# A change to a kernel

A Trainium2 kernel in raw Bass. Each change is traced through the code before it is run; then its result is given, and at the end why.

## The inputs

From the reference program:

~~~python
kernel_name = 'mk_xattn_ffn_d2_seqx_r4_0efcf5'
~~~

The reference program's inputs, by name, type and shape:

~~~text
x: float32 [4, 1024, 256]
ctx_512: float32 [4, 77, 128]
L0_xattn_Wq: float32 [256, 256]
L0_xattn_bq: float32 [256]
L0_xattn_Wk: float32 [128, 256]
L0_xattn_bk: float32 [256]
L0_xattn_Wv: float32 [128, 256]
L0_xattn_bv: float32 [256]
L0_xattn_Wo: float32 [256, 256]
L0_xattn_bo: float32 [256]
L0_ffn_wg: float32 [256, 8]
L0_ffn_w1: float32 [8, 256, 512]
L0_ffn_w3: float32 [8, 256, 512]
L0_ffn_w2: float32 [8, 512, 256]
L1_xattn_Wq: float32 [256, 256]
L1_xattn_Wkv: float32 [512, 128]
L1_xattn_Wo: float32 [256, 256]
L1_ffn_router_W: float32 [256, 15]
L1_ffn_router_b: float32 [15]
L1_ffn_sW1: float32 [256, 256]
L1_ffn_sb1: float32 [256]
L1_ffn_sW2: float32 [256, 256]
L1_ffn_sb2: float32 [256]
L1_ffn_eW1: float32 [15, 256, 256]
L1_ffn_eb1: float32 [15, 256]
L1_ffn_eW2: float32 [15, 256, 256]
L1_ffn_eb2: float32 [15, 256]
~~~

## The kernel

This version passes the check below. Parts that the changes do not touch are left out, as marked.

~~~python
from contextlib import ExitStack
from dataclasses import dataclass
from typing import Callable
import concourse.bass as bass
from concourse import mybir
ALU = mybir.AluOpType
ACT = mybir.ActivationFunctionType
F32 = mybir.dt.float32
F32R = mybir.dt.float32r
I32 = mybir.dt.int32
AX_X = mybir.AxisListType.X
P = 128
BATCH, SEQ, D = 4, 1024, 256
TOK = BATCH * SEQ
NT = TOK // P
GT = 4
GN = GT * P
NG = TOK // GN
GB = SEQ // GN
DC = D // P
KV, CTX = 77, 128
H, DH = 16, 16
HC = H // DC
# ... lines 24 to 33 left out
class Signal:
    def __init__(self, sem, events, by=1, after=None):
        self.sem, self.by, self.n = sem, by, 0
        self.events = list(events)
        start = after.last if after else 0
# ... lines 39 to 60 left out
def build(nc, A, out):
    ctx = ExitStack()
    def signal(name, events, by=1, after=None):
        sem = after.sem if after else ctx.enter_context(nc.semaphore("s_" + name))
        return Signal(sem, events, by, after)
    def landing(name, events, after=None):
        return signal(name, events, 16, after)
    def sb(stack, name, shape, dt=F32):
        return stack.enter_context(nc.sbuf_tensor(name, shape, dt))
# ... lines 70 to 75 left out
    with ctx:
        bank = [ctx.enter_context(nc.psum_tensor(f"bank{i}", [P, BANK], F32)) for i in range(8)]
# ... lines 78 to 80 left out
        head, pair = sb(ctx, "head", [P, HC]), sb(ctx, "pair", [P, 2])
# ... lines 82 to 91 left out
        PHASES = ("attn0", "gate", "swiglu", "attn1", "router")
        phase_end = ctx.enter_context(nc.semaphore("s_phase_end"))
        ln_stats = signal("ln_stats", grid(3, NG, 2 * GT))
        ln_var = signal("ln_var", grid(3, NG))
        ln_rstd = signal("ln_rstd", grid(3, NG))
        ln_out = []
        for q in range(4):
            ln_out.append(signal(f"ln_out{q}", grid(range(1 - q % 2, NG), GT), after=ln_out[q - 2] if q > 1 else None))
        ln_first = signal("ln_first", grid((0, 2), GT))
# ... lines 101 to 114 left out
        def ln_root(pool, q, g, t):
            rstd, b = t[2], g % 2
            pool.wait_ge(*ln_var(q, g))
            pool.tensor_tensor(rstd[:, b, 1, :], rstd[:, b, 0, :], neg_half[:, :], ALU.pow).then_inc(
                *ln_rstd.inc(q, g))
        def ln_apply(dve, q, g, t, xn, js, first=False):
            mv, rstd, b = t[1], t[2], g % 2
            dve.wait_ge(*ln_rstd(q, g))
            for j in js:
                dve.tensor_scalar(xn[:, j, :], x_sb[:, g * GT + j, :], mv[:, b, j, 0:1], rstd[:, b, 1, j:j + 1],
                                  ALU.subtract, ALU.mult).then_inc(
                    *(ln_first.inc(q, j) if first else ln_out[q].inc(g, j)))
        def end_of(eng, name):
            eng.drain().then_inc(phase_end, 1)
# ... lines 129 to 135 stand in the diff
        NPAIR, NCK = H // 2, H // 2 + DC
        REST = 2 * KV - P
        WIDTH = [32 * (j or 3) + REST for j in range(4)]
        START = [sum(WIDTH[j + 1:]) for j in range(4)]
        VAT = (0, 4, 5, 6)
        RING, VW = 17, DH + 1
        MASKS = ("ones", "pair1", "head_from", "head_to", "mask1", "mask_a", "mask_b", "rest1", "rest_from", "rest_to")
# ... lines 143 to 154 left out
        a_kaug_hi, a_kaug_lo = signal("a_kaug_hi", grid(2, DC, 4)), signal("a_kaug_lo", grid(2, DC, 4, 2))
        a_kaug_hi2, a_kaug_one = landing("a_kaug_hi2", grid(2)), signal("a_kaug_one", grid(2, BATCH))
        a_kleft = signal("a_kleft", grid(2, 4))
        a_v_p, a_v, a_vp = signal("a_v_p", grid(2, BATCH)), signal("a_v", grid(2, BATCH, 2)), signal(
# ... lines 159 to 165 left out
        a_max_p, a_nmax = signal("a_max_p", grid(2, NG, 4 * GT)), signal("a_nmax", grid(2, NG, 4 * GT))
        a_nmaxT_p, a_nmaxT = signal("a_nmaxT_p", grid(2, NG)), signal("a_nmaxT", grid(2, NG))
        a_s_p, a_prob = signal("a_s_p", grid(2, NG * NCK)), signal("a_prob", grid(2, NG * NCK))
        a_pv_p, a_recip, a_on = (signal("a_" + k, grid(2, NG, GT)) for k in ("pv_p", "recip", "on"))
        a_oT_p, a_oT_hi, a_oT_lo = (signal("a_oT_" + k, grid(2, NG, DC)) for k in ("p", "hi", "lo"))
        a_y_p, a_y, a_x = (signal("a_" + k, grid(2, NG, 2)) for k in ("y_p", "y", "x"))
        a_yb = signal("a_yb", grid(NG, 2))
# ... lines 173 to 178 stand in the diff
            with st:
                n = f"a{L}_"
                ln = ln_tiles(st, n)
                kaug = sb(st, n + "kaug", [P, NPAIR, BATCH, 2, KV], F32R)
                kleft = sb(st, n + "kleft", [P, DC, BATCH, sum(WIDTH)], F32R)
                kblk = [sb(st, n + f"kblk{i}", [P, DC, HC, KV], F32R) for i in range(2)]
                k_hi = sb(st, n + "k_hi", [P, DC, BATCH * KV], F32R)
# ... lines 186 to 196 left out
                q_hi, q_lo = sb(st, n + "q_hi", [P, DC, GN], F32R), sb(st, n + "q_lo", [P, DC, GN], F32R)
# ... lines 198 to 205 left out
            stage_q = late[:, 2 * D:4 * D].rearrange("p (c n) -> p c n", c=DC)
            stage_o = late[:, 4 * D:6 * D].rearrange("p (c n) -> p c n", c=DC)
            ctx_sb = late[0:KV, 6 * D:6 * D + BATCH * CTX].rearrange("p (b c) -> p b c", b=BATCH)
            ctxT = late[:, 8 * D:8 * D + BATCH * 2 * KV].rearrange("p (b i s) -> p b i s", b=BATCH, i=2)
            ctxl = late[:, 11 * D:11 * D + BATCH * P].rearrange("p (b s) -> p b s", b=BATCH)
            k_lo = oT_lo[:].rearrange("p c n -> p (c n)")[:, 0:DC * BATCH * KV].rearrange("p (c n) -> p c n", c=DC)
# ... lines 212 to 231 stand in the diff
                        m = matmul3(e, bank[1 - m_][:, :], wq_hi[:, c, ws], wq_lo[:, c, ws], xT_hi[:, c, :],
                                    xT_lo[:, c, :], c == 0, c == DC - 1)
                    m.then_inc(*a_q_p.inc(L, g, m_))
                def top(g, i):
                    m_, j, half = i // (2 * GT), i // 2 % GT, i % 2
                    b = g // GB
                    if i == 0:
                        e.wait_ge(*(a_kblk(L, b, DC - 1) if b else a_kblk0(L, DC - 1)))
# ... lines 240 to 258 stand in the diff
                    m.then_inc(*a_nmaxT_p.inc(L, g))
                def score(g, s):
                    k, b = g * NCK + s, g // GB
                    half = s // 5
                    u = (g * DC + half) % 3
                    w = bank[4 + k % 2]
# ... lines 265 to 278 left out
                        if k == 4:
                            e.wait_ge(*a_kleft(L, 3))
                        for j in (3, 2, 1, 0):
                            m = e.matmul(w[0:WIDTH[j], :], kleft[rows_, half, b, START[j]:START[j] + WIDTH[j]],
                                         qaug[u][rows_, j, :], start=(j == 3), stop=(j == 0))
                    m.then_inc(*a_s_p.inc(L, k))
# ... lines 285 to 292 stand in the diff
                def values(g, i):
                    j, half, r = i // NCK, i % NCK // 5, i % 5
                    w, b, ts = bank[6 + j % 2], g // GB, slice(j * P, (j + 1) * P)
                    if i % NCK == 0:
                        if j >= 2:
                            e.wait_ge(*a_on(L, g, j - 2))
                        elif g > 0:
# ... lines 300 to 319 left out
                def out_turn(g, c):
                    e.wait_ge(*a_on(L, g, GT - 1))
                    if g + 2 < NG:
                        e.wait_ge(*a_nmax(L, g + 2, 4 * GT - 2 + c))
                    elif g > 0:
# ... lines 325 to 330 left out
                def back(g, k):
# ... lines 332 to 339 left out
                    elif k == 12:
# ... lines 341 to 349 left out
                for b in range(BATCH):
                    m = e.transpose(bank[2][:, b * KV:(b + 1) * KV], ctx_sb[:, b, :], ident[0:KV, 0:KV])
                m.then_inc(*a_ctxT_p.inc(L))
                e.wait_ge(*a_in["wk"](L))
                e.wait_ge(*a_ctxT(L, 1))
                for m_ in range(DC):
                    e.matmul(bank[4 + m_][:, 0:BATCH * KV].rearrange("p (b s) -> p b s", b=BATCH),
                             wk[:, m_ * P:(m_ + 1) * P], ctxT[:, :, 0, :], start=True, stop=True).then_inc(
                        *a_k_p.inc(L, m_))
                for c in range(DC):
# ... lines 360 to 375 stand in the diff
                            route.pe_logits(e, g - 3, i // 2 - 2)
                        if g + 1 < NG:
                            top(g + 1, i)
# ... lines 379 to 385 stand in the diff
                            for k in range(at, at + 4):
                                back(g - 2, k)
                        if routed(g - 3):
                            if i == 2:
                                e.wait_ge(*(a_q_lo(L, g + 1, 1) if g + 1 < NG else a_nmaxT(L, NG - 1)))
                                route.pe_turn(e, g - 3, 0)
                            elif i == 4:
# ... lines 393 to 405 stand in the diff
                            out_turn(g - 1, c)
# ... lines 407 to 417 stand in the diff
                end_of(e, phase)
            def act(e):
                def apply(g, js):
                    e.wait_ge(*a_shift(g))
                    e.wait_ge(*a_xT_p(L, g - 1, DC - 1))
                    for j in js:
                        e.activation(xn[:, j, :], x_sb[:, g * GT + j, :], ACT.Identity, bias=shift[:, g % 2, j:j + 1],
                                     scale=ln[2][:, g % 2, 1, j:j + 1]).then_inc(*ln_out[q_ln].inc(g, j))
                def turned(g, c):
                    e.wait_ge(*a_xT_p(L, g, c))
                    if g > 0:
                        e.wait_ge(*a_q_p(L, g - 1, DC - 1))
                    e.activation(xT_hi[:, c, :], bank[c][:, :], ACT.Copy).then_inc(*a_xT_hi.inc(L, g, c))
                def query(g, m_):
                    e.wait_ge(*a_q_p(L, g, m_))
                    if g == 0 and biased:
                        e.wait_ge(*a_bias["bq"]())
                    if g > 0:
                        e.wait_ge(*a_qaug[((g - 1) * DC + m_) % 3](L, g - 1, m_, 11))
                        e.wait_ge(*a_max_p(L, g - 1, 4 * GT - 1))
                    e.activation(q_hi[:, m_, :], bank[1 - m_][:, :], ACT.Identity, bias=qb[:, m_:m_ + 1]).then_inc(
                        *a_q_hi.inc(L, g, m_))
# ... lines 440 to 462 left out
                ctxT_p = bank[2][:, 0:BATCH * KV].rearrange("p (b i s) -> p b i s", b=BATCH, i=1)
                e.wait_ge(*a_ctxT_p(L))
                e.activation(ctxT[:, :, :, :], ctxT_p.broadcast_to([P, BATCH, 2, KV]), ACT.Copy).then_inc(
                    *a_ctxT.inc(L, 0))
                e.wait_ge(*a_blank(L, "ctxl"))
                e.activation(ctxl.rearrange("p b (j s) -> p b j s", j=4)[:, :, :, 0:REST],
                             ctxT_p[:, :, :, KV - REST:].broadcast_to([P, BATCH, 4, REST]), ACT.Copy).then_inc(
# ... lines 470 to 476 left out
                for m_ in range(DC):
                    e.wait_ge(*a_k_p(L, m_))
                    e.activation(k_hi[:, m_, :], bank[4 + m_][:, 0:BATCH * KV], ACT.Identity,
# ... lines 480 to 482 left out
                def one_hot(b):
                    e.activation(kaug[96:96 + H, :, b, :, :],
                                 ident[96:96 + H, 96:96 + H].rearrange("p (r i o) -> p r i o", i=2, o=1).broadcast_to(
                                     [H, NPAIR, 2, KV]), ACT.Copy).then_inc(*a_kaug_one.inc(L, b))
# ... lines 487 to 494 left out
                for c in range(DC):
                    turned(0, c)
# ... lines 497 to 500 left out
                key_low(0, 1)
                for m_ in range(DC):
                    query(0, m_)
                for m_ in range(DC):
                    for r in range(4):
                        if (m_, r) not in ((0, 0), (0, 1)):
# ... lines 507 to 517 stand in the diff
                                apply(g + 2, (0, 1))
                            if g > 1:
# ... lines 520 to 526 stand in the diff
                                apply(g + 2, (2, 3))
                            if routed(g - 3):
                                route.act_turned(e, g - 3, 1)
                        if s == 1 and g > 1:
                            back(g - 2, 1)
                        if s == 2 and routed(g - 3):
                            route.act_exponent(e, g - 3)
                        if s in (2, 3) and g + 2 < NG:
                            turned(g + 2, s - 2)
                        if s == 5 and routed(g - 3):
                            route.act_behind(e, g - 3)
                        if s in (6, 8) and g + 2 < NG:
                            query(g + 2, s // 8)
# ... lines 540 to 546 left out
                end_of(e, phase)
            def dve(e):
                def turned(g, c):
                    e.wait_ge(*a_xT_hi(L, g, c))
                    e.tensor_tensor(xT_lo[:, c, :], bank[c][:, :], f(xT_hi[:, c, :]), ALU.subtract).then_inc(
                        *a_xT_lo.inc(L, g, c))
                def query(g, m_):
                    e.wait_ge(*a_q_hi(L, g, m_))
                    e.scalar_tensor_tensor(out=q_lo[:, m_, :], in0=bank[1 - m_][:, :], scalar=qb[:, m_:m_ + 1],
                                           in1=f(q_hi[:, m_, :]), op0=ALU.add, op1=ALU.subtract).then_inc(
                        *a_q_lo.inc(L, g, m_))
                def top(g, i):
                    m_, j, half = i // (2 * GT), i // 2 % GT, i % 2
                    h0 = m_ * HC + half * HC // 2
                    e.wait_ge(*a_max_p(L, g, i))
# ... lines 562 to 568 stand in the diff
                    if g > 0:
                        for m_ in range(DC):
                            e.wait_ge(*a_qmax[((g - 1) * DC + m_) % 3](L, g - 1, m_))
                    e.tensor_copy(nmaxT[:, :], bank[0][0:H, :]).then_inc(*a_nmaxT.inc(L, g))
                def make_values(b):
                    e.wait_ge(*a_v_p(L, b))
                    if b == 0 and biased:
# ... lines 576 to 578 left out
                    for i in range(2):
                        if biased:
                            e.tensor_tensor(vt[:, 2 * (b % 2) + i, :], bank[6 + i][:, 0:D], bvb[:], ALU.add).then_inc(
                                *a_v.inc(L, b, i))
                        else:
                            e.tensor_copy(vt[:, 2 * (b % 2) + i, :], bank[6 + i][:, 0:D]).then_inc(*a_v.inc(L, b, i))
# ... lines 585 to 602 left out
                def norm(g, part):
                    if part == 0:
                        e.wait_ge(*x_io[g]("load" if L == 0 else "reload"))
                        if g >= 3:
                            e.wait_ge(*ln_out[q_ln](g - 2, GT - 1))
                    ln_sums(e, q_ln, g, ln, range(2 * part, 2 * part + 2))
                    if part == 1:
                        ln_variance(e, q_ln, g, ln)
                        if L == 1 and g >= 3:
                            e.tensor_scalar(neg[:, g % 2, :], ln[1][:, g % 2, :, 0], -1.0, None, ALU.mult).then_inc(
                                *a_neg.inc(g))
                if not biased:
                    e.memset(qb[:], 0.0).then_inc(*a_nobias.inc("qb"))
                if L == 0:
                    e.wait_ge(*a_mask("rest_to"))
                    e.tensor_reduce(pair[:], head[:].rearrange("p (a i) -> p i a", i=2), AX_X, ALU.add).then_inc(
                        *a_pair.inc())
                for part in range(2):
                    norm(0, part)
                e.wait_ge(*a_wq_hi(L))
                e.tensor_tensor(wq_lo[:], stage_q, f(wq_hi[:]), ALU.subtract).then_inc(*a_wq_lo.inc(L))
                ln_apply(e, q_ln, 0, ln, xn, range(GT), first=True)
# ... lines 625 to 628 left out
                for m_ in range(DC):
                    e.wait_ge(*a_k_hi(L, m_))
                    e.scalar_tensor_tensor(out=k_lo[:, m_, :], in0=bank[4 + m_][:, 0:BATCH * KV],
                                           scalar=qb[:, DC + m_:DC + m_ + 1], in1=f(k_hi[:, m_, :]), op0=ALU.add,
                                           op1=ALU.subtract).then_inc(*a_k_lo.inc(L, m_))
                for c in range(DC):
                    turned(0, c)
                for m_ in range(DC):
                    e.tensor_tensor(
                        kblk[0][:, m_, :, :],
                        f(k_hi[:, m_, 0:KV]).rearrange("p (o s) -> p o s", o=1).broadcast_to([P, HC, KV]),
                        head[:].rearrange("p (h o) -> p h o", o=1).broadcast_to([P, HC, KV]),
                        ALU.mult).then_inc(*a_kblk0.inc(L, m_))
                for part in range(2):
                    norm(1, part)
                if biased:
# ... lines 645 to 660 stand in the diff
                        if g > 0 and i % 4 == 0 and i > 0:
                            normalise(g - 1, i // 4 - 1)
                        elif g == 0 and i % 4 == 3:
                            make_values(i // 4)
                        if g + 3 < NG and i in (1, 2):
                            norm(g + 3, i - 1)
                        if routed(g - 3):
                            if i == 6:
                                route.dve_logit(e, g - 3)
                            elif i == 9:
                                route.dve_sum(e, g - 3)
                                route.dve_top(e, g - 3, (0,))
                            elif i in (10, 11):
                                route.dve_top(e, g - 3, (i - 9,))
                            elif i == 13:
                                route.dve_top(e, g - 3, (3,))
                                route.dve_number(e, g - 3)
                            elif i == 14:
                                route.dve_count(e, g - 3)
                        if g + 2 < NG and i in (10, 11):
                            turned(g + 2, i - 10)
# ... lines 682 to 686 left out
                    if g + 1 < NG:
                        top_turned(g + 1)
                    if g + 2 < NG:
                        query(g + 2, 0)
# ... lines 691 to 697 left out
                    if g + 2 < NG:
                        query(g + 2, 1)
                end_of(e, phase)
            def pool(e):
                def normed(g):
                    ln_root(e, q_ln, g, ln)
                    if g > 0:
                        e.wait_ge(*a_xT_p(L, g - 1, DC - 1))
                    ln_apply(e, q_ln, g, ln, xn, range(GT))
                def scaled(g):
                    ln_root(e, q_ln, g, ln)
                    e.wait_ge(*ln_rstd(q_ln, g))
# ... lines 710 to 712 left out
                def key_block(b):
# ... lines 714 to 717 left out
                    for m_ in range(DC):
                        e.tensor_tensor(
                            kblk[b % 2][:, m_, :, :],
                            f(k_hi[:, m_, b * KV:(b + 1) * KV]).rearrange("p (o s) -> p o s", o=1).broadcast_to(
                                [P, HC, KV]),
                            head[:].rearrange("p (h o) -> p h o", o=1).broadcast_to([P, HC, KV]),
                            ALU.mult).then_inc(*a_kblk.inc(L, b, m_))
                def make_values(b):
                    dup = vt[:, 2 * (b % 2), :].rearrange("p (c r i d) -> p c r i d", r=4, i=2, d=DH)
                    left = vt[:, 2 * (b % 2) + 1, :].rearrange("p (c r i d) -> p c r i d", r=4, i=2, d=DH)
                    e.wait_ge(*a_v(L, b, 1))
# ... lines 729 to 743 left out
                if L == 0:
# ... lines 745 to 747 left out
                    e.affine_select(out=head[:], in_=head[:], compare_op=ALU.is_ge, fill=0.0, base=0,
                                    pattern=[[-DH, HC]], channel_multiplier=1).then_inc(*a_mask.inc("head_from"))
                    e.wait_ge(*a_mask("head_from"))
                    e.affine_select(out=head[:], in_=head[:], compare_op=ALU.is_ge, fill=0.0, base=DH - 1,
                                    pattern=[[DH, HC]], channel_multiplier=-1).then_inc(*a_mask.inc("head_to"))
                    e.memset(mask[:], 1.0).then_inc(*a_mask.inc("mask1"))
                    e.wait_ge(*a_mask("mask1"))
                    e.affine_select(out=mask[:, 0:1], in_=mask[:, 0:1], compare_op=ALU.is_ge, fill=0.0, base=KV - 1,
                                    pattern=[[0, 1]], channel_multiplier=-1).then_inc(*a_mask.inc("mask_a"))
                    e.affine_select(out=mask[:, 1:2], in_=mask[:, 1:2], compare_op=ALU.is_ge, fill=0.0, base=-KV,
# ... lines 758 to 760 left out
                    e.affine_select(out=rest[:], in_=rest[:], compare_op=ALU.is_ge, fill=0.0, base=0,
                                    pattern=[[-32, 4]], channel_multiplier=1).then_inc(*a_mask.inc("rest_from"))
                    e.wait_ge(*a_mask("rest_from"))
                    e.affine_select(out=rest[:], in_=rest[:], compare_op=ALU.is_ge, fill=0.0, base=REST - 1,
                                    pattern=[[32, 4]], channel_multiplier=-1).then_inc(*a_mask.inc("rest_to"))
                    e.wait_ge(*a_mask("rest_to"))
# ... lines 767 to 772 stand in the diff
                    ln_root(e, q_ln, 0, ln)
                if L == 0:
                    e.wait_ge(*a_pair())
                for m_ in range(DC):
                    e.wait_ge(*a_k_hi(L, m_))
# ... lines 778 to 784 stand in the diff
                                [32, 2, BATCH, KV]),
                            pair[q, :].rearrange("p (i o u) -> p i o u", o=1, u=1).broadcast_to([32, 2, BATCH, KV]),
                            ALU.mult).then_inc(*a_kaug_hi.inc(L, m_, r))
                e.wait_ge(*a_kaug_hi(L, DC - 1, 3))
                normed(1)
                e.wait_ge(*a_blank(L, "vl"))
# ... lines 791 to 801 left out
                for j in range(4):
                    e.tensor_copy(kleft[0:96 + H, :, :, START[j] + 32 * j:START[j] + 32 * j + REST],
                                  f(kaug[0:96 + H, :, :, 1, KV - REST:].rearrange("p (c r) b s -> p c r b s", r=4)[
# ... lines 805 to 826 left out
                def send(g, r, at):
                    for i in at:
                        if r + 1 < NG:
                            e.wait_ge(*a_nmax(L, r + 1, 5 * i // 4))
                        elif i > 1:
# ... lines 832 to 856 left out
                if L == 0:
                    end_of(e, phase)
                else:
                    after(e, phase)
            def sp(e):
                def load_x(g):
                    ts = slice(g * GT, (g + 1) * GT)
                    if L == 0:
                        e.dma_start(x_sb[:, ts, :], x_in[:, ts, :]).then_inc(*x_io[g].inc("load"))
                    else:
                        e.dma_start(x_sb[:, ts, :], rows(acc_d)[:, ts, :]).then_inc(*x_io[g].inc("reload"))
                def augment(g, m_):
# ... lines 869 to 873 left out
                    for r in range(4):
                        for i, (at, src) in enumerate(((0, q_hi), (32, q_hi), (64, q_lo))):
                            e.dma_start(f(qaug[u][at:at + 32, r, :]), f(src[32 * r:32 * r + 32, m_, :])).then_inc(
                                *a_qaug[u].inc(L, g, m_, 3 * r + i))
                def augment_max(g):
                    e.wait_ge(*a_nmaxT(L, g))
                    for m_ in range(DC):
                        u = (g * DC + m_) % 3
# ... lines 882 to 893 stand in the diff
                    e.dma_start(qb[:, DC:2 * DC], A["L0_xattn_bk"]).then_inc(*a_bias["bk"].inc())
                load_x(1)
                load_x(2)
                e.dma_start(wv, wv_d).then_inc(*a_in["wv"].inc(L))
                e.dma_start(stage_o, wo_d.rearrange("(c p) n -> p c n", p=P)).then_inc(*a_in["wo"].inc(L))
                if biased:
# ... lines 900 to 903 left out
                for g in range(3, NG):
                    load_x(g)
# ... lines 906 to 910 left out
                e.wait_ge(*a_kaug_hi(L, DC - 1, 3))
# ... lines 912 to 922 left out
                end_of(e, phase)
# ... lines 924 to 937 left out
        g_sel_p = signal("g_sel_p", [("turn",)] + grid(("count",), BITS)
                         + [("tot",), ("tot2",), ("score",), ("slot",)])
        def expert_choice(phase, score, slot, stage, wts):
# ... lines 941 to 963 left out
            def pe(e):
                def turn(g):
                    e.wait_ge(*ln_out[1](g, GT - 1))
                    for c in range(DC):
                        i = 2 * g + c
                        if i >= 3:
                            e.wait_ge(*g_xT((i - 3) // 2, (i - 3) % 2))
                        for j in range(GT):
                            m = e.transpose(bank[i % 3][:, j * P:(j + 1) * P],
                                            xn[:, g * GT + j, c * P:(c + 1) * P], ident[:, :])
                        m.then_inc(*g_xT_p.inc(g, c))
# ... lines 975 to 984 left out
                for g in range(NG):
                    turn(g)
# ... lines 987 to 993 left out
                m.then_inc(*g_sel_p.inc("turn"))
# ... lines 995 to 1009 left out
                end_of(e, phase)
            def act(e):
# ... lines 1012 to 1024 left out
                end_of(e, phase)
            def dve(e):
                def norm(g, part):
                    if part == 0:
                        ln_sums(e, 1, g, ln, range(GT))
                        ln_variance(e, 1, g, ln)
                    else:
                        ln_apply(e, 1, g, ln, xn[:, g * GT:(g + 1) * GT, :], range(GT))
                norm(0, 0)
                for g in range(NG):
                    if g + 1 < NG:
                        norm(g + 1, 0)
                    norm(g, 1)
                lgv = logits[:, 0:NT * E0].rearrange("p (t e) -> p t e", e=E0)
                e.wait_ge(*g_logit_p(NG - 1, GT - 1))
                e.tensor_reduce(red[:, 0, :], lgv, AX_X, ALU.max).then_inc(*g_soft.inc("max"))
# ... lines 1041 to 1043 left out
                e.tensor_reduce(red[:, 1, :], lg[:], AX_X, ALU.add).then_inc(*g_soft.inc("sum"))
# ... lines 1045 to 1051 left out
                e.wait_ge(*g_sel_p("turn"))
# ... lines 1053 to 1107 left out
                end_of(e, phase)
            def pool(e):
# ... lines 1110 to 1125 left out
                end_of(e, phase)
            def sp(e):
# ... lines 1128 to 1133 left out
                for g in range(NG):
                    ts = slice(g * GT, (g + 1) * GT)
                    e.wait_ge(*ln_out[1](g, GT - 1))
                    e.dma_start(rows(xn_d)[:, ts, :], xn[:, ts, :]).then_inc(*g_xn.inc(g))
                end_of(e, phase)
# ... lines 1139 to 1150 left out
        s_gather = [landing(f"s_gather{i}", grid(range(i, NB0, 3), GT)) for i in range(3)]
        s_stage = [landing(f"s_stage{k}", grid(E0)) for k in range(3)]
        s_w_hi, s_w_lo = signal("s_w_hi", grid(E0, 3)), signal("s_w_lo", grid(E0, 3))
        s_xs = signal("s_xs", grid(NB0, GT))
        s_xT_p, s_xT_hi, s_xT_lo = (signal("s_xT_" + k, grid(NB0, DC)) for k in ("p", "hi", "lo"))
        s_h_p = signal("s_h_p", grid(NB0, HCH, 2))
        s_silu, s_h32, s_h_hi, s_h_lo = (signal("s_" + k, grid(NB0, HCH)) for k in ("silu", "h32", "h_hi", "h_lo"))
        s_y_p, s_y = signal("s_y_p", grid(NB0, GT)), signal("s_y", grid(NB0, GT))
# ... lines 1159 to 1168 left out
        def experts_swiglu(phase, st, score, slot, stage, wts):
# ... lines 1170 to 1199 left out
            def piece(i, s):
                return [i // NBE * HCH + s] if i < NB0 and i % NBE == 0 else []
            def pe(e):
# ... lines 1203 to 1215 left out
                def turn(i, c):
                    if i > 0:
                        e.wait_ge(*s_xT_lo(i - 1, c))
                    e.wait_ge(*s_xs(i, GT - 1))
                    for j in range(GT):
                        m = e.transpose(bank[c][:, j * P:(j + 1) * P], xs[:, j, c * P:(c + 1) * P], ident[:, :])
                    m.then_inc(*s_xT_p.inc(i, c))
# ... lines 1223 to 1236 left out
                def output(i, j):
# ... lines 1238 to 1242 left out
                    elif i > 0:
# ... lines 1244 to 1253 left out
                for c in range(DC):
                    turn(0, c)
                for i in range(NB0 + 1):
                    for s in range(HCH):
                        if s in (1, 2) and i + 1 < NB0:
                            turn(i + 1, s - 1)
                        if i < NB0:
# ... lines 1261 to 1263 left out
                        for x, at in listing(i, s):
                            if 2 <= at < 6:
                                list_part(x, (at - 2) * LT)
                            elif at == 7:
                                list_turn(x)
                end_of(e, phase)
            def act(e):
# ... lines 1271 to 1285 left out
                def turned(i, c):
                    e.wait_ge(*s_xT_p(i, c))
                    if i >= 2:
                        e.wait_ge(*s_h_p(i - 2, HCH - 1, 1))
                    e.activation(xT[i % 2][0][:, c, :], bank[c][:, :], ACT.Copy).then_inc(*s_xT_hi.inc(i, c))
                def hidden(i, m_):
# ... lines 1292 to 1296 left out
                    if m_ == 0 and i + 1 < NB0:
# ... lines 1298 to 1302 left out
                def output(i, j):
                    e.wait_ge(*s_y_p(i, j))
                    if i >= 2:
                        e.wait_ge(*y0_added[i % 2](i - 2, GT - 1))
# ... lines 1307 to 1313 left out
                for c in range(DC):
                    turned(0, c)
                for i in range(NB0 + 1):
                    for s in range(HCH):
                        if s in (1, 2) and i + 1 < NB0:
                            turned(i + 1, s - 1)
                        if i < NB0:
# ... lines 1321 to 1327 left out
                end_of(e, phase)
            def dve(e):
# ... lines 1330 to 1363 left out
                def list_step(x, at):
                    if at == 0:
                        list_payload(x)
                    elif at < 5:
                        list_rows(x, (at - 1) * LT)
                    elif at == 6:
                        list_copy(x)
                    elif at == 7:
# ... lines 1372 to 1376 left out
                def turned(i, c):
                    e.wait_ge(*s_xT_hi(i, c))
                    e.tensor_tensor(xT[i % 2][1][:, c, :], bank[c][:, :], f(xT[i % 2][0][:, c, :]),
                                    ALU.subtract).then_inc(*s_xT_lo.inc(i, c))
# ... lines 1381 to 1405 left out
                for c in range(DC):
                    turned(0, c)
                for i in range(NB0 + 1):
                    for s in range(HCH):
                        if s in (1, 2) and i + 1 < NB0:
                            turned(i + 1, s - 1)
                        if i < NB0:
# ... lines 1413 to 1419 left out
                end_of(e, phase)
            def pool(e):
# ... lines 1422 to 1434 left out
                def scatter(i):
# ... lines 1436 to 1439 left out
                    if half == 0 and x > 0:
                        for k in (i - 2, i - 1):
                            e.wait_ge(*y0_added[k % 2](k, GT - 1))
                    for j in range(GT):
                        at = half * GT + j
                        e.wait_ge(*s_y(i, j))
                        e.indirect_dma_start(
                            out=acc_d, out_offset=bass.IndirectOffsetOnAxis(ap=ids[:, x, at:at + 1], axis=0),
                            in_=y_sb[i % 2][:, j, :], in_offset=None, compute_op=ALU.add).then_inc(
                            *y0_added[i % 2].inc(i, j))
# ... lines 1450 to 1452 left out
                       allow_small_or_imprecise_dtypes=True).then_inc(*s_iota.inc("tok"))
                gather(0)
                gather(1)
                for i in range(NB0 + 1):
                    if i + 2 < NB0:
                        gather(i + 2)
# ... lines 1459 to 1465 stand in the diff
                    src = A[f"L1_ffn_eW{half + 1}"][x] if x < E1 else A[f"L1_ffn_sW{half + 1}"]
                    e.dma_start(raw[k % 2][:], src.rearrange("(c p) n -> p c n", p=P)).then_inc(*p_raw[k % 2].inc(k))
                def store(k):
                    e.wait_ge(*p_lo(k))
                    for i, half in enumerate((half_hi, half_lo)):
                        e.dma_start(f(split_d[i][:, k * 2 * D:(k + 1) * 2 * D]),
# ... lines 1472 to 1485 left out
                end_of(e, phase)
# ... lines 1487 to 1516 left out
        class Route:
            def __init__(self, st, rstd, shift):
                n = "rt_"
                self.rstd, self.shift = rstd, shift
                self.logits = bank[2][:, HC // 2 * KV:HC // 2 * KV + GT * E1]
# ... lines 1522 to 1537 left out
            def pe_turn(self, e, g, half):
                w = bank[0]
                e.wait_ge(*ln_out[3](g, GT - 1))
                if half:
                    e.wait_ge(*r_x32(g, 0))
                elif g > 0:
# ... lines 1544 to 1549 left out
            def pe_logits(self, e, g, half):
# ... lines 1551 to 1553 left out
                elif half == 0:
# ... lines 1555 to 1572 left out
            def act_apply(self, e, g):
# ... lines 1574 to 1576 left out
                for j in range(GT):
                    t = g * GT + j
                    e.activation(self.rec[ROW_AT[g]][:, j, 0:D], x_sb[:, t, :], ACT.Identity, bias=self.shift[:, t:t + 1],
                                 scale=self.rstd[:, t:t + 1]).then_inc(*ln_out[3].inc(g, j))
# ... lines 1581 to 1611 left out
            def dve_logit(self, e, g):
# ... lines 1613 to 1620 left out
                e.tensor_reduce(red[:, 0, :], pr[:], AX_X, ALU.max).then_inc(*r_top.inc(g, "max"))
                e.wait_ge(*r_top(g, "max"))
                e.tensor_tensor(pr[:], pr[:], self.over_e(red[:, 0, :]), ALU.subtract).then_inc(*r_top.inc(g, "diff"))
            def dve_sum(self, e, g):
                e.wait_ge(*r_exp(g))
                e.tensor_reduce(self.red[:, 1, :], self.pr[:], AX_X, ALU.add).then_inc(*r_top.inc(g, "sum"))
# ... lines 1627 to 1650 left out
            def dve_count(self, e, g):
                count = self.count
                e.wait_ge(*r_top(g, "chosen"))
                e.tensor_reduce(self.sel[:], self.chosen[:].rearrange("p t k e -> p t e k"), AX_X, ALU.add).then_inc(
# ... lines 1655 to 1666 left out
            def dve_place(self, e, g):
# ... lines 1668 to 1675 left out
                e.tensor_reduce(self.slot_f[:], self.chosen[:], AX_X, ALU.add).then_inc(*r_top.inc(g, "slot_f"))
# ... lines 1677 to 1717 left out
        def router(phase, keep, room, braw, blo, row_expert, row_n, blank, per, per_i, end_i):
# ... lines 1719 to 1722 left out
            def pe(e):
# ... lines 1724 to 1732 left out
                end_of(e, phase)
# ... lines 1734 to 1736 left out
            def act(e):
# ... lines 1738 to 1748 left out
                end_of(e, phase)
            def dve(e):
# ... lines 1751 to 1797 left out
                e.tensor_reduce(expert_f[:], past, AX_X, ALU.add).then_inc(*r_block.inc("expert"))
# ... lines 1799 to 1802 left out
                e.tensor_reduce(blkf[:, 0, :], past, AX_X, ALU.add).then_inc(*r_block.inc("row"))
# ... lines 1804 to 1815 left out
                end_of(e, phase)
            def pool(e):
# ... lines 1818 to 1830 left out
                after(e, phase)
            def sp(e):
# ... lines 1833 to 1853 left out
                end_of(e, phase)
            return Phase(pe, act, dve, pool, sp)
        b_load = [landing(f"b_load{i}", grid(range(i, NU, XG), CB), a) for i, a in enumerate(a_qmax + [g_xn])]
        b_xT_p, b_xT_hi, b_xT_lo = (signal("b_xT_" + k, grid(NU), after=a) for k, a in (
            ("p", s_xT_p), ("hi", s_xT_hi), ("lo", s_xT_lo)))
        b_h_p, b_h32 = signal("b_h_p", grid(NU), after=s_h_p), signal("b_h32", grid(NU), after=s_h32)
        b_hT_p, b_hT_hi, b_hT_lo = (signal("b_hT_" + k, grid(NU), after=a) for k, a in (
            ("p", s_silu), ("hi", s_h_hi), ("lo", s_h_lo)))
        b_id = signal("b_id", grid(NU, CB + 2), after=s_xs)
        b_y_p, b_y = signal("b_y_p", grid(NU), after=s_y_p), signal("b_y", grid(NU), after=s_y)
        b_stored = [landing(f"b_stored{i}", grid(range(i, NU, YB), CB), s_gather[i]) for i in range(YB)]
        f_xn = signal("f_xn", grid(NG), after=ln_out[3])
        f_xT_p = signal("f_xT_p", grid(NG, DC), after=r_xT_p)
        f_x_hi, f_x_lo = signal("f_x_hi", grid(NG, DC), after=r_x32), signal("f_x_lo", grid(NG, DC))
        f_h_p, f_h_hi, f_h_lo = (signal("f_" + k, grid(NG, N2)) for k in ("h_p", "h_hi", "h_lo"))
        f_y_p, f_sum = signal("f_y_p", grid(NG, 2)), signal("f_sum", grid(NG, 2 + TOP))
        class Shared:
# ... lines 1871 to 1873 left out
            def turn(self, e, g):
                e.wait_ge(*f_xn(g))
                for c in range(DC):
                    e.wait_ge(*(f_x_lo(g - 1, c) if g else b_xT_lo(NU - 1)))
                    for j in range(GT):
                        m = e.transpose(bank[c][:, j * P:(j + 1) * P], self.xn[:, j, c * P:(c + 1) * P], ident[:, :])
                    m.then_inc(*f_xT_p.inc(g, c))
# ... lines 1881 to 1899 left out
            def turned(self, e, g):
                for c in range(DC):
                    e.wait_ge(*f_xT_p(g, c))
                    e.activation(self.x[g % 2][0][c], bank[c][:, :], ACT.Copy).then_inc(*f_x_hi.inc(g, c))
# ... lines 1904 to 1930 left out
        def experts_relu(keep, xg, xT, h32, hT, y_sb, own, place, ids, xn):
# ... lines 1932 to 1936 left out
            def pe(e):
                expert = {}
                def turn(w, src):
                    for c in range(2):
                        for j in range(CB):
                            m = e.transpose(w[:, (c * CB + j) * P:(c * CB + j + 1) * P], src[:, j, c * P:(c + 1) * P],
                                            ident[:, :])
                    return m
# ... lines 1945 to 1958 left out
                def turn_x(i):
# ... lines 1960 to 1962 left out
                    turn(bank[i % 2], xg[i % XG]).then_inc(*b_xT_p.inc(i))
# ... lines 1964 to 1968 left out
                def turn_h(i):
# ... lines 1970 to 1972 left out
                    turn(bank[4 + i % 2], h32[i % 2]).then_inc(*b_hT_p.inc(i))
# ... lines 1974 to 1981 left out
                for s in range(-3, NU):
# ... lines 1983 to 1988 left out
                    if s == NU - 2:
                        first.turn(e, 0)
# ... lines 1991 to 1993 left out
            def act(e):
                for s in range(-3, NU):
# ... lines 1996 to 2016 left out
                    if s == NU - 2:
                        first.turned(e, 0)
# ... lines 2019 to 2029 left out
                    elif s == NU - 2:
                        first.apply(e, 1)
                first.act_hidden(e, 0)
            def dve(e):
# ... lines 2034 to 2036 left out
                def destination(i):
# ... lines 2038 to 2050 left out
                    e.tensor_reduce(to[:], own[:], AX_X, ALU.add).then_inc(*b_id.inc(i, CB))
# ... lines 2052 to 2090 left out
        def shared(keep, xn, x0, h0, results):
# ... lines 2092 to 2098 left out
            def pe(e):
# ... lines 2100 to 2113 left out
                steps.turn(e, 1)
                for g in range(NG):
                    if g + 1 < NG:
                        steps.hidden(e, g + 1)
                    if g + 2 < NG:
                        steps.turn(e, g + 2)
                    output(g)
            def act(e):
                steps.turned(e, 1)
                steps.apply(e, 2)
                for g in range(1, NG):
                    steps.act_hidden(e, g)
                    if g + 1 < NG:
                        steps.turned(e, g + 1)
# ... lines 2128 to 2165 left out
        with ExitStack() as st:
# ... lines 2167 to 2171 left out
            swiglu = experts_swiglu("swiglu", st, score, slot, stage, wts)
# ... lines 2173 to 2190 left out
        def _(eng):
            attn0.sp(eng)
            gate.sp(eng)
            swiglu.sp(eng)
# ... lines 2195 to 2199 left out
        def _(eng):
            attn0.pool(eng)
            gate.pool(eng)
            swiglu.pool(eng)
# ... lines 2204 to 2208 left out
        def _(eng):
            attn0.act(eng)
            gate.act(eng)
            swiglu.act(eng)
# ... lines 2213 to 2217 left out
        def _(eng):
            attn0.dve(eng)
            gate.dve(eng)
            swiglu.dve(eng)
# ... lines 2222 to 2226 left out
        def _(eng):
            attn0.pe(eng)
            gate.pe(eng)
            swiglu.pe(eng)
# ... lines 2231 to 2258 left out
~~~

## The check

Each version is built for the chip and then run in the instruction-level simulator with its race detector on. The run must end, and the outputs must be finite and agree with the reference within bounds. A version can fail by a data race, a semaphore race, a deadlock, NaN or inf, wrong values, a read of memory that it has not written, or a refusal by the build. The simulator fills memory that was never written with NaN and refuses most reads of bytes that still belong to an earlier tile.

## Change 1, to the kernel above

~~~diff
--- before.py
+++ after.py
@@ -129,7 +129,10 @@
             after(eng, name)
         def after(eng, name):
             at = PHASES.index(name)
-            eng.wait_ge(phase_end, 5 * (at + 1) - max(0, at - 2))
+            eng.wait_ge(phase_end, 5 * (at + 1) - max(0, at - 1))
+            if name == "swiglu":
+                eng.wait_ge(*y0_added[0](NB0 - 2, GT - 1))
+                eng.wait_ge(*y0_added[1](NB0 - 1, GT - 1))
         NBE = CAP // GN
         NB0 = E0 * NBE
         y0_added = [landing(f"y0_added{i}", grid(range(i, NB0, 2), GT)) for i in range(2)]
@@ -173,6 +176,8 @@
         a_neg, a_shift = (signal("a_" + k, grid(range(3, NG))) for k in ("neg", "shift"))
         def attention(L, phase, wq_d, wk_d, wv_d, wo_d, biased):
             q_ln = 2 * L
+            def top_bank(g, i):
+                return bank[(2, 3, 6, 7)[i % 4]] if g == 0 else bank[2 + i % 2]
             def routed(g):
                 return L == 1 and g >= 0
             st = ExitStack()
@@ -212,20 +217,20 @@
             vt = on
             def pe(e):
                 def turn(g, c):
-                    if g == 1 and c == 0:
-                        e.wait_ge(*a_nmaxT(L, 0))
                     if g > 0:
                         e.wait_ge(*a_q_lo(L, g - 1, 1 - c))
+                        e.wait_ge(*ln_out[q_ln](g, GT - 1))
                     if g >= 4 and c == 1:
                         e.wait_ge(*a_y(L, g - 4, 1))
-                    e.wait_ge(*(ln_out[q_ln](g, GT - 1) if g else ln_first(q_ln, GT - 1)))
                     for j in range(GT):
+                        if g == 0 and c == 0:
+                            e.wait_ge(*ln_first(q_ln, j))
                         m = e.transpose(bank[c][:, j * P:(j + 1) * P], xn[:, j, c * P:(c + 1) * P], ident[:, :])
                     m.then_inc(*a_xT_p.inc(L, g, c))
                 def query(g, m_):
                     e.wait_ge(*a_xT_lo(L, g, DC - 1))
                     e.wait_ge(*a_wq_lo(L))
-                    if m_ == 1 and g > 1:
+                    if m_ == 1 and g > 0:
                         e.wait_ge(*a_nmaxT(L, g - 1))
                     ws = slice(m_ * P, (m_ + 1) * P)
                     for c in range(DC):
@@ -240,19 +245,22 @@
                     e.wait_ge(*a_q_lo(L, g, m_))
                     if i == 8 and routed(g - 4):
                         e.wait_ge(*r_top(g - 4, "logit"))
+                    elif g == 0:
+                        if i >= 4:
+                            e.wait_ge(*a_nmax(L, 0, i - 4))
                     elif i >= 2:
                         e.wait_ge(*a_nmax(L, g, i - 2))
                     elif g >= 3:
                         e.wait_ge(*a_oT_lo(L, g - 3, i))
-                    elif g > 0:
+                    else:
                         e.wait_ge(*a_nmax(L, g - 1, 4 * GT - 2 + i))
                     hs = slice(half * HC // 2, (half + 1) * HC // 2)
-                    e.matmul(bank[2 + i % 2][:, 0:HC // 2 * KV], q_hi[:, m_, j * P:(j + 1) * P],
+                    e.matmul(top_bank(g, i)[:, 0:HC // 2 * KV], q_hi[:, m_, j * P:(j + 1) * P],
                              kblk[b % 2][:, m_, hs, :].rearrange("p h s -> p (h s)"), start=True,
                              stop=True).then_inc(*a_max_p.inc(L, g, i))
                 def top_turn(g):
                     e.wait_ge(*a_nmax(L, g, 4 * GT - 1))
-                    if 0 < g < NG - 1:
+                    if g < NG - 1:
                         e.wait_ge(*a_xT_lo(L, g + 1, 0))
                     for j in range(GT):
                         m = e.transpose(bank[0][0:H, j * P:(j + 1) * P], nmax[:, j, :], ident[:, :])
@@ -285,8 +293,7 @@
                 def make_values(b):
                     e.wait_ge(*a_in["wv"](L))
                     e.wait_ge(*a_ctxT(L, 1))
-                    if b > 0:
-                        e.wait_ge(*a_v(L, b - 1, 1))
+                    e.wait_ge(*(a_v(L, b - 1, 1) if b else a_nmax(L, 0, 4 * GT - 1)))
                     e.matmul(bank[6][:, 0:D], ctxT[:, b, :, :].rearrange("p i s -> p (i s)")[:, 0:P], wv, start=True,
                              stop=True)
                     e.matmul(bank[7][:, 0:D], ctxl[:, b, :], wv, start=True, stop=True).then_inc(*a_v_p.inc(L, b))
@@ -360,16 +367,9 @@
                     turn(0, c)
                 for m_ in range(DC):
                     query(0, m_)
-                for i in range(4 * GT):
-                    top(0, i)
-                top_turn(0)
-                for c in range(DC):
-                    turn(1, c)
-                for m_ in range(DC):
-                    query(1, m_)
-                for g in range(NG + 1):
+                for g in range(-1, NG + 1):
                     for i in range(4 * GT):
-                        if i in range(3, 14, 2) and g < NG:
+                        if i in range(3, 14, 2) and 0 <= g < NG:
                             score(g, i // 2 - 1)
                         if routed(g - 3) and i in (4, 6):
                             e.wait_ge(*(a_nmax(L, g + 1, i - 2) if g + 1 < NG else a_oT_lo(L, g - 2, 0)))
@@ -379,7 +379,7 @@
                         if g > 0:
                             for k in range(i * NCK * GT // (4 * GT), (i + 1) * NCK * GT // (4 * GT)):
                                 values(g - 1, k)
-                        elif i % 4 == 3:
+                        elif g == 0 and i % 4 == 3:
                             make_values(i // 4)
                         if g > 1 and i in (0, 1, 2, 4, 5, 6):
                             at = (0, 4, 8, 8, 12, 16, 20)[i]
@@ -393,13 +393,13 @@
                                 route.pe_turn(e, g - 3, 1)
                         if g + 2 < NG and i in (8, 9):
                             turn(g + 2, i - 8)
-                    if g < NG:
+                    if 0 <= g < NG:
                         score(g, 6)
                     if g + 2 < NG:
                         query(g + 2, 0)
                     if g + 1 < NG:
                         top_turn(g + 1)
-                    if g < NG:
+                    if 0 <= g < NG:
                         score(g, 7)
                     if g > 0:
                         for c in range(DC):
@@ -407,11 +407,11 @@
                     if routed(g - 3):
                         e.wait_ge(*a_on(L, g - 1, 2))
                         route.pe_ranks(e, g - 3)
-                    if g < NG:
+                    if 0 <= g < NG:
                         score(g, 8)
                     if g + 2 < NG:
                         query(g + 2, 1)
-                    if g < NG:
+                    if 0 <= g < NG:
                         score(g, 9)
                 for k in range(24):
                     back(NG - 1, k)
@@ -507,11 +507,7 @@
                             key_low(m_, r)
                 one_hot(2)
                 one_hot(3)
-                for c in range(DC):
-                    turned(1, c)
-                for m_ in range(DC):
-                    query(1, m_)
-                for g in range(NG + 1):
+                for g in range(-1, NG + 1):
                     for s in range(NCK):
                         if s == 0:
                             if L == 1 and 3 <= g + 2 < NG:
@@ -520,7 +516,7 @@
                                 back(g - 2, 0)
                             if routed(g - 3):
                                 route.act_turned(e, g - 3, 0)
-                        if g < NG:
+                        if 0 <= g < NG:
                             exp(g, s)
                         if s == 0:
                             if L == 1 and 3 <= g + 2 < NG:
@@ -562,7 +558,7 @@
                     if i == 0 and g > 0:
                         e.wait_ge(*a_nmaxT_p(L, g - 1))
                     e.tensor_reduce(nmax[:, j, h0:h0 + HC // 2],
-                                    bank[2 + i % 2][:, 0:HC // 2 * KV].rearrange("p (h s) -> p h s", s=KV), AX_X,
+                                    top_bank(g, i)[:, 0:HC // 2 * KV].rearrange("p (h s) -> p h s", s=KV), AX_X,
                                     ALU.max, negate=True).then_inc(*a_nmax.inc(L, g, i))
                 def top_turned(g):
                     e.wait_ge(*a_nmaxT_p(L, g))
@@ -645,16 +641,7 @@
                     e.wait_ge(*a_bias["bq"]())
                 for m_ in range(DC):
                     query(0, m_)
-                for i in range(4 * GT):
-                    top(0, i)
-                    if i in (8, 9):
-                        norm(2, i - 8)
-                top_turned(0)
-                for c in range(DC):
-                    turned(1, c)
-                for m_ in range(DC):
-                    query(1, m_)
-                for g in range(NG + 1):
+                for g in range(-1, NG + 1):
                     for i in range(4 * GT):
                         if g + 1 < NG:
                             top(g + 1, i)
@@ -767,6 +754,7 @@
                 e.memset(f(kleft[:]), 0.0).then_inc(*a_blank.inc(L, "kleft"))
                 if L == 1:
                     ln_root(e, q_ln, 0, ln)
+                    e.wait_ge(*ln_first(q_ln, GT - 1))
                 e.memset(vp[:], 0.0).then_inc(*a_blank.inc(L, "vp"))
                 e.memset(vl[:], 0.0).then_inc(*a_blank.inc(L, "vl"))
                 if L == 0:
@@ -778,7 +766,7 @@
                     for r in range(4):
                         q = slice(32 * r, 32 * r + 32)
                         i = 4 * m_ + r
-                        e.wait_ge(*(a_kaug_hi(L, (i - 1) // 4, (i - 1) % 4) if i else ln_rstd(q_ln, 0)))
+                        e.wait_ge(*(a_kaug_hi(L, (i - 1) // 4, (i - 1) % 4) if i else ln_first(q_ln, GT - 1)))
                         e.tensor_tensor(
                             kaug[0:32, m_ * 4 + r, :, :, :].rearrange("p b i s -> p i b s"),
                             f(k_hi[q, m_, :]).rearrange("p (o b s) -> p o b s", o=1, b=BATCH).broadcast_to(
@@ -882,12 +870,9 @@
                         e.dma_start(f(qaug[u][96:96 + H, :, :]),
                                     f(nmaxT[:, :]).rearrange("p (o t) -> p o t", o=1).broadcast_to([H, 4, GN])
                                     ).then_inc(*a_qmax[u].inc(L, g, m_))
-                if L == 1:
-                    e.wait_ge(*y0_added[0](NB0 - 2, GT - 1))
-                    e.wait_ge(*y0_added[1](NB0 - 1, GT - 1))
+                load_x(0)
                 e.dma_start(ctx_sb[:, :, :], A["ctx_512"].rearrange("b s c -> s b c")).then_inc(*a_in["ctx"].inc(L))
                 e.dma_start(wk, wk_d).then_inc(*a_in["wk"].inc(L))
-                load_x(0)
                 e.dma_start(stage_q, wq_d.rearrange("(c p) n -> p c n", p=P)).then_inc(*a_in["wq"].inc(L))
                 if biased:
                     e.dma_start(qb[:, 0:DC], A["L0_xattn_bq"]).then_inc(*a_bias["bq"].inc())
@@ -1459,7 +1444,7 @@
                     if i > 1:
                         scatter(i - 2)
                 scatter(NB0 - 1)
-                end_of(e, phase)
+                after(e, phase)
             def sp(e):
                 def fetch(k):
                     x, half = divmod(k, 2)
~~~

### Trace

1. Hunks in order.
 - `after`: the count term changes from `at - 2` to `at - 1`. The name "swiglu" adds two `y0_added` waits on every engine.
 - `top_bank`: banks 2, 3, 6, 7 for g = 0, else 2 and 3.
 - PE `turn`: drops the `a_nmaxT(L, 0)` wait, takes `ln_first` per j. PE `query`: `g > 1` becomes `g > 0`.
 - PE `top` and `top_turn`: new waits and banks. `make_values(0)` waits for `a_nmax(L, 0, 15)`.
 - PE, ACT, DVE: the group-0 prelude is folded into `range(-1, NG + 1)` with guards.
 - Pool: `ln_first` waits before `vp` (L = 1) and before `kaug`.
 - SP: `load_x(0)` first, its `y0_added` waits gone.
 - Pool swiglu: `after` in place of `end_of`.

2. Phase counts. The engines' increments are now attn0 5, gate 5, swiglu 4 (no Pool), attn1 4 (Pool takes `after` when L = 1), router 4. Running totals: 5, 10, 14, 18, 22. The formula gives 5, 10, 15-1 = 14, 20-2 = 18, 25-3 = 22. All agree. Can another increment stand in for one of the 14? No engine reaches the drain of attn1 before it has itself passed 14, and Pool adds nothing in between. The count is unambiguous.

3. What did Pool's drain protect? Pool's printed swiglu work is an iota, gathers and scatters. Gathers land under `s_gather` and are consumed before `s_xs`. Scatters read `y_sb` and `ids` by DMA and add into `acc_d`. Now every engine waits `y0_added[0](NB0 - 2, GT - 1)` and `y0_added[1](NB0 - 1, GT - 1)`, the last event of each signal. The Trainium skill's page on DMA says only the full count proves landing, and these are the full counts. `load_x(0)` for L = 1 reads `acc_d` after them, in SP's queue order. Closed. The lines 1422 to 1434 are left out; nothing printed shows other Pool work there.

4. SP order. For L = 0 `load_x(0)` writes x_sb, `ctx_sb` lies in `late`, and each transfer has its own signal. Moving the first load forward breaks no order.

5. PE at g = -1, NG = 8. No score; `routed(-4)` is false; `top(0, i)` for i = 0..15; `turn(1, 0)` at i = 8 and `turn(1, 1)` at i = 9; then `query(1, 0)`, `top_turn(0)`, `query(1, 1)`. `make_values` is guarded by `elif g == 0`, otherwise it would have run twice. No `out_turn`, since `g > 0` fails.

6. Banks of `top(0, i)`. i = 0..3 write banks 2, 3, 6, 7 with no bank wait. Bank 2 held the ctx transposes; PE has already waited `a_ctxT(L, 1)`, whose ACT copy comes after `a_ctxT(L, 0)`. Banks 3, 6 and 7 have no printed earlier user in the phase, and the phase before ended behind drains. From i = 4, `a_nmax(L, 0, i - 4)` is exactly the last reader of the same bank: i = 6 uses bank 6, last used at i = 2. DVE reads `top_bank(g, i)`, the same function. Each output is 4*77 = 308 fp32, within 512.

7. Handover of those banks. `top(1, 0)` falls to the `else`: `a_nmax(L, 0, 14)`; `top(1, 1)` waits for 15. Bank 2 was last used at i = 12, bank 3 at i = 13, both earlier on DVE. Banks 6 and 7 were last used at i = 14 and 15, and `make_values(0)` waits for `a_nmax(L, 0, 15)` before writing them. Dropping to the two-bank form is sound. For g = 2 the same `else` waits for `a_nmax(L, 1, 14 + i)`; g >= 3 keeps the `a_oT_lo` wait.

8. Banks 0 and 1. `query(0, 1)` used bank 0, `query(0, 0)` bank 1. `turn(1, 0)` waits `a_q_lo(L, 0, 1)`, `turn(1, 1)` waits `a_q_lo(L, 0, 0)`; both imply the ACT read. Could the lost `a_nmaxT(L, 0)` wait expose bank 0? `top_turn(0)` is now later than `turn(1, 0)` and waits `a_xT_lo(L, 1, 0)` because the condition became `g < NG - 1`. `query(1, 0)` writes bank 1 after `a_xT_lo(L, 1, 1)`. `query(1, 1)` writes bank 0 after `a_nmaxT(L, 0)`, supplied by `g > 0`. The next `turn(2, 0)` waits `a_q_lo(L, 1, 1)`, hence after all of these.

9. First transposes. `turn(0, 0)` waits `ln_first(q_ln, j)` for each j before reading `xn[:, j, :]`; `turn(0, 1)` follows in the same queue after j = 3 was met. For g = 1 the `ln_out[q_ln](1, 3)` wait is kept. Pool's `normed(1)` overwrites xn only after `a_xT_p(L, 0, 1)`.

10. SBUF reuse on ACT. At g = -1, s = 2, 3 give `turned(1, 0)`, `turned(1, 1)`; s = 6, 8 give `query(1, 0)`, `query(1, 1)` since 6 // 8 = 0 and 8 // 8 = 1. `xT_hi` is overwritten after `a_q_p(L, 0, 1)`. `q_hi` is overwritten after `a_qaug(..., 11)` for that half and `a_max_p(L, 0, 15)`. The DMA reads of `q_lo` are behind the same `a_qaug` wait, and DVE's `query(1, m)` follows `a_q_hi`. `exp` is guarded; `back` and `apply` need g > 1 or g + 2 >= 3. Lines 540 to 546 are left out.

11. DVE at g = -1. `top(0, i)`; `norm(2, 0)`, `norm(2, 1)` at i = 1, 2 replace those once at i = 8, 9; `turned(1, 0)`, `turned(1, 1)` at i = 10, 11; then `top_turned(0)`, `query(1, 0)`, `query(1, 1)`. Each `.inc` still comes once in event order: norm groups 0, 1, 2, then 3 at g = 0. Is the b = 0 statistics slot free for group 2? Its readers are DVE's own `ln_variance(0)` and `ln_apply(0)` and Pool's `ln_root(0)`. PE's waits on `ln_first` and DVE's own `top(0, 0)` wait on `a_max_p` put the completion of `ln_apply(0)` before `norm(2, 0)` at i = 1. Lines 682 to 686 and 691 to 697 are left out.

12. Deadlock in the folded loop. DVE at i = 10 needs `xT_hi(1, 0)`, which needs PE's `turn(1, 0)` after `top(0, 8)`. That top needs `nmax(0, 4)`, already issued by DVE. `turn(1, 0)` also needs Pool's `normed(1)`, which needs `norm(1)` (before the DVE loop), `a_xT_p(0, 1)` and the kaug chain. PE's `top_turn(0)` needs `a_xT_lo(1, 0)`, issued by DVE at i = 10, and `nmax(0, 15)`, issued at i = 15; DVE's later `top(0, 11..15)` needs only PE tops issued before `top_turn`. PE's `query(1, 1)` needs `nmaxT(0)`: DVE performs `top_turned(0)` before its `query(1, 0)`. ACT's `query(1, 0)` needs PE's `query(1, 0)`, which does not wait for ACT beyond `turned`. No cycle.

13. Pool's new waits. `ln_first(q_ln, 3)` needs DVE's `ln_apply(0)`, which needs `a_wq_hi` and `ln_rstd(0)`. For L = 1, `ln_root` stands directly before the wait. For L = 0, `ln_root(e, q_ln, 0, ln)` is issued before the kaug loop, and the mask work DVE waits on (`rest_to`) is earlier still. DVE issues the pair reduction ahead of `norm(0)`, so `a_pair` is no obstacle. ACT's `key_low` waits hold back no work that feeds `ln_first`, as far as printed. The old `ln_rstd` wait is implied by `ln_first`. No cycle appears.

14. Weighing. Counts, banks, buffers and queue orders all close. The riskiest new access is the use of banks 6 and 7 by `top(0, i)` ahead of `make_values(0)`; the `a_nmax(L, 0, 4 * GT - 1)` wait closes it. The second is Pool's missing phase increment, closed by the 14 and by both final `y0_added` waits. What remains is the unseen code run at g = -1. The forecast is that the version passes.

Verdict before the run: it passes the check (chance of passing: 88 in 100).

### Result

The version passed the check. It also gave the right result on a Trainium2 chip.

## Why change 1 passed

A near version failed with a semaphore race:

~~~text
SemaphoreRace: Pool (I-3432) increments semaphore 109:s_phase_end from 14 to 15 and is not ordered after SP (I-523)'s wait for it >= 14, which can be met by DVE (I-9251) (incremented it to 12), PE (I-15670) (incremented it to 13), Activation (I-5881) (incremented it to 14) and also by PE (I-15670) (incremented it to 13), Activation (I-5881) (incremented it to 14) and this update: on hardware the wait may pass after either.
~~~

From that version to this one:

~~~diff
--- before.py
+++ after.py
@@ -1445,5 +1445,5 @@
                         scatter(i - 2)
                 scatter(NB0 - 1)
-                end_of(e, phase)
+                after(e, phase)
             def sp(e):
                 def fetch(k):
~~~

The change lowers the shared threshold to `5 * (at + 1) - max(0, at - 1)`, so after swiglu (`at` = 2) every engine waits for 14. That is exact only if four engines increment in that phase. Counts: attn0 5, gate 5, swiglu 4, giving 14. The line that keeps it right is Pool's `after(e, phase)`, which waits without incrementing.

The near version kept `end_of(e, phase)` there, with the same threshold. Pool's drain then made a fifth swiglu increment, 15 in all. The message shows this: DVE to 12, PE to 13, Activation to 14, Pool from 14 to 15, while SP waits for 14. It also names a second set that can meet the wait: PE, Activation and Pool, without DVE. The rule, that a wait must not be satisfiable by different increments, comes from the message and the check.

Without a Pool increment, its scatters into `acc_d` are covered by the two `y0_added` waits that `after` makes for "swiglu" on every engine. The Trainium skill's DMA page says the full count means that the data has landed. SP's `load_x(0)` in attn1 reads `acc_d` only after them.

The trace in hindsight. The forecast was right. Step 2 decided it: it recounts to 14, 18 and 22 on both sides, the count the near version broke, and step 3 supplies the DMA ordering. Steps 6 to 8 close the four-bank start and the bank 0 and 1 handovers. Step 3 rests partly on left-out lines for the Pool swiglu work and the use of `s_gather`, and on an unprinted value of `NB0` for the last events. Steps 6, 10, 11, 12 and 13 rest partly on unseen lines as well. The pass settles those doubts for the checker, and the correct chip result agrees. Step 14 ranked banks 6 and 7 above the phase count, while the near version's failure shows how tight the count was.

To carry over. When an engine's increment is removed from a shared phase semaphore, recount every later phase's total against the threshold, and check that the asynchronous work that engine issued has its own completion waits.
